# Attention block with layer norm and coupling-network feed-forward rounds

A Trainium2 kernel in raw Bass, and a series of changes to it. Each change is traced through the code, then its result is given.

The kernel runs 16 batches of attention and then six feed-forward half rounds over the stored states. In each batch the TensorE scores nine tiles into the PSUM tensors `S[0]` to `S[2]`, the ScalarE exponentiates them, and `weigh` accumulates the weighted values in `O`. The bank `M` is shared in turn by projections, transposes and the output projection, which ScalarE and VectorE read back. In the rounds, `dense1`, `dense2`, `dense3` and `spread_z` alternate with Gelu and Tanh passes on the ScalarE and state updates elsewhere. Each engine follows its own instruction stream, and counting semaphores order the streams.

## The inputs

The reference program's inputs, by name, type and shape:

~~~text
L0_attn_x: float32 [16, 256, 128]
L0_attn_Wq: float32 [128, 128]
L0_attn_Wk: float32 [32, 128]
L0_attn_Wv: float32 [32, 128]
L0_attn_Wg: float32 [32, 128]
L0_attn_Wo: float32 [128, 128]
L0_attn_q_gain: float32 [16]
L0_attn_lambda_param: float32 [16]
L0_ffn_cn_w1: float32 [128, 128]
L0_ffn_cn_b1: float32 [128]
L0_ffn_cn_w2: float32 [128, 64]
L0_ffn_cn_b2: float32 [64]
L0_ffn_cn_w3: float32 [64, 32]
L0_ffn_cn_b3: float32 [32]
L0_ffn_cn_w4: float32 [32, 1]
L0_ffn_cn_b4: float32 [1]
L0_ffn_gc_w1: float32 [128, 64]
L0_ffn_gc_b1: float32 [64]
L0_ffn_gc_w2: float32 [64, 32]
L0_ffn_gc_b2: float32 [32]
L0_ffn_gc_w3: float32 [32, 1]
L0_ffn_gc_b3: float32 [1]
L0_ffn_adaptive_range: float32 [1]
~~~

## The kernel

This version passes the check below. Parts that the changes do not touch are left out, as marked.

~~~python
import concourse.bass as bass
from concourse import mybir
from contextlib import ExitStack
F32 = mybir.dt.float32
BF16 = mybir.dt.bfloat16
I32 = mybir.dt.int32
ALU = mybir.AluOpType
ACT = mybir.ActivationFunctionType
AX = mybir.AxisListType
BATCH, SEQ, DIM = 16, 256, 128
HEADS, G, HD = 16, 4, 8
R = HEADS // G
HALF = HD // 2
T = SEQ // 128
KV = G * HD
QK = DIM + KV
PROJ = DIM + 3 * KV
SLOTS = 8
OUTROW = HALF + 1
PAD = 3 * OUTROW
VWIDTH = PAD + 32
SAFE_GAIN = 8.0
FUTURE = -1e30
CYCLES = 3
TOK = BATCH * SEQ
NEWTON = 2
ROOT_BITS = float(0x5F3759DF)
LN_EPS = 1e-5
TINY = 1e-15
RMS_EPS = 1.1920928955078125e-07
KINDS = [(0, 0), (0, 1), (1, 1)]
DIAGONAL = (0, 2)
PAIRS = G // 2
EDGE = 64
QUARTER = 32
PAST, LATE, MIDDLE = range(3)
TILES = ([(PAST, s, h) for s in range(2) for h in range(PAIRS)] + [(LATE, s, h) for s in range(2) for h in range(PAIRS)]
         + [(MIDDLE, None, None)])
TILE_BUFFER = (0, 1, 2, 0, 1, 2, 0, 1, 2)
TILE_BEFORE = (6, 7, 8, 0, 1, 2, 3, 4, 5)
MIX_PAD = OUTROW
MIX_WIDTH = MIX_PAD + 32
MIXES = 3
MIX_MIDDLE = 2
STORED_QUARTERS = ((0, 1, 2, 3), (3, 2, 1, 0))
TOKEN_QUARTERS = ((2, 1, 0, 3), (0, 1, 2, 3))
MASKS = 2 * 128 + 2 * EDGE + 128
BLOCKS = len(KINDS) * R * 2
# ... lines 49 to 57 left out
def block_of(tile, h, j, spread):
    c, m = divmod(j, 2)
    at = h * TOK // 2 + c * 4 * SEQ
    half = tile[:, at:at + 4 * SEQ]
    if spread:
        return half.rearrange("p (a m n) -> p m a n", a=2, m=2)[:, m, :, :]
    return half.rearrange("p (m a n) -> p m a n", a=2, m=2)[:, m, :, :]
def enters_spread(u):
    return u // 2 % 2 == 1
def leaves_spread(u):
    return not enters_spread(u)
def block_kernel(nc, A, out):
    ctx = ExitStack()
    with ctx:
        def sb(name, shape, dt=F32):
            return ctx.enter_context(nc.sbuf_tensor(name, shape, dt))
        def ps(name, shape, dt=F32):
            return ctx.enter_context(nc.psum_tensor(name, shape, dt))
        def sem(name):
            return ctx.enter_context(nc.semaphore(name))
# ... lines 78 to 119 left out
        NQ = T * R * 2 * G
        NK = T * 2 * G
# ... lines 122 to 149 left out
        X = sb("X", [128, TOK])
        Y = sb("Y", [128, TOK])
# ... lines 152 to 190 left out
        S = [ps(f"S{i}", [128, 2, R * 128]) for i in range(3)]
        O = ps("O", [128, R * 128])
        M = ps("M", [128, 512])
        MB, MA, MC = S[2][:, 0, :], S[2][:, 1, :], M[:, :]
        Z_BANKS = (MB, MA, O[:, :], MC)
        BACK_BANKS = (S[1][:, 0, :], S[1][:, 1, :], S[0][:, 0, :], S[0][:, 1, :], MB, MA, O[:, :], MC)
        def back_chunk(f, t):
            bank = BACK_BANKS[0 if f == 7 and t >= 2 else f]
            return bank[:, t * 128:(t + 1) * 128]
        TURN_BANKS = (O[:, :].bitcast(BF16), S[2][:, 1, :].bitcast(BF16))
        KEY_BANK = S[2][:, 0, :].bitcast(BF16)
        MAX_BANKS = (S[1][:, 0, :], S[1][:, 1, :])
        MAX_TURN_BANKS = tuple(bank.bitcast(BF16) for bank in MAX_BANKS)
        names = ("w_proj_loaded gain_loaded trig_loaded warm_ready key_gain_ready first_parts_ready ident_future_loaded w_out_loaded ffn_loaded tables_ready zeros_ready biases_halved "
                 "proj_done qkvg_ready gate_ready values_ready mixed_ready "
                 "square_done sum_sq_done sum_eps_done bits_step_done estimate_ready root_step_done rstd_ready turned_done rotated_done roped_done "
                 "part0_done rest1_done part1_done parts_ready gain_step_done bounded_ready ident16_ready own_loaded "
                 "middle_half_done block_part_done block_scored block_max_done max_step_done max_parts_ready "
                 "q0_turned_max q1_turned_max q0_ready_max q1_ready_max "
                 "q0_turned q1_turned k_turned q0_ready q1_ready k_ready qk_turned "
                 "o_ready o_turned rden_done heads_done heads_turned headsT_ready projected summed_done "
                 "stats_done moments_done var_eps_done ln_rstd_ready x1_ready x1_turned X0_ready xsum_ready "
                 "zeros_done powers_ready w_out_step_done gains_ready g1_done hg1_ready g2_done hg2_ready g3_done tanh_g_ready steady_done ratio_ready first_Y_loaded "
                 "h3_done gelu3_done "
# ... lines 215 to 244 left out
        def _(sp):
# ... lines 246 to 269 left out
            def swap_first(start, count):
                at = slice(start, start + 512)
                to_low, to_high, of_low, of_high = Y[0:64, at], Y[64:128, at], X0[0:64, at], X0[64:128, at]
                sp.wait_ge(n_["X0_ready"], count * 2)
                reach(sp, n_["first_Y_loaded"], (count - 1) * 32)
                sp.dma_start(to_low, of_high).then_inc(n_["first_Y_loaded"], 16)
                sp.dma_start(to_high, of_low).then_inc(n_["first_Y_loaded"], 16)
            def turn_parts(b):
                p = b % 2
                sp.wait_ge(n_["parts_ready"], b + 1)
                if b >= 2:
                    sp.wait_ge(scores_done[len(TILES) - 1], b - 1)
                sp.dma_start(qk[p][:, :, :], parts[:, :, :, :].rearrange("p u s d -> p (u s d)"), transpose=True)\
                  .then_inc(n_["qk_turned"], 16)
# ... lines 284 to 320 left out
        def _(pe):
            def project(b, p, half_b):
                reach(pe, n_["qkvg_ready"], b)
                reach(pe, n_["summed_done"], b - 3)
                pe.wait_ge(xT_loaded[p], (half_b + 1) * 16)
                for t in range(T):
                    mm = pe.matmul(M[:, t * PROJ:(t + 1) * PROJ], xT_in[p][:, t * 128:(t + 1) * 128], w_proj[:, :],
                                   start=True, stop=True)
                mm.then_inc(n_["proj_done"], 1)
# ... lines 330 to 362 left out
            def blocks_for_maximum(b, p):
                operands_turned(b)
                reach(pe, exp_done[7], b)
                for k, (kt, qt) in enumerate(KINDS):
                    for n in range(R * 2):
                        if k * R * 2 + n >= 2:
                            pe.wait_ge(n_["block_max_done"], b * BLOCKS + k * R * 2 + n - 1)
                        r, s = n // 2, n % 2
                        bank = MAX_BANKS[n % 2]
                        for g in range(G):
                            cols = bank[:, g * 128:(g + 1) * 128]
                            step = (k * R * 2 + n) * (G - 1) + g
                            if g > 0:
                                pe.wait_ge(n_["block_part_done"], b * BLOCKS * (G - 1) + step)
                            mm = pe.matmul(cols, qT[p][group_rows(g), qt, r, s, :], kT[p][group_rows(g), kt, s, :],
                                           start=True, stop=k not in DIAGONAL)
                            if k in DIAGONAL:
                                mm = pe.matmul(cols, ident16[:, :], future16[:, qt, :], start=False, stop=True)
                            mm.then_inc(n_["block_part_done" if g < G - 1 else "block_scored"], 1)
                for t in range(T):
                    turn_queries(b, t, "max_parts_ready", "turned_max", MAX_TURN_BANKS)
# ... lines 384 to 387 left out
            def past_scores(p, bank, s, h):
# ... lines 389 to 392 left out
                return mm
            def late_quarter(p, n, e):
                _, s, h = TILES[n]
                for t in range(T):
# ... lines 397 to 411 left out
            def late_mask(n):
                _, _, h = TILES[n]
                for t in range(T):
                    for j in range(2):
                        rows = halves((j + h) % 2)
                        edge = ident16[rows, rows].rearrange("p (e o n) -> p e o n", e=2, o=1).broadcast_to([EDGE, 2, R, QUARTER])
                        mm = pe.matmul(S[TILE_BUFFER[n]][halves(1 - t), j, t * 256:(t + 1) * 256], edge16[rows, t, :], edge,
                                       start=False, stop=True, skip_group_check=True)
                mm.then_inc(scores_done[n], 1)
            def middle_part(p, n, h):
                for s in range(2):
                    for t in range(T):
                        for j in range(2):
                            rows = group_rows(2 * h + j)
                            at = (2 * h + s) * 128
                            pe.matmul(S[TILE_BUFFER[n]][halves(t), j, at:at + 128], kT[p][rows, t, s, halves(t)],
                                      quarters(p, rows, t, s)[:, 1 + t], start=s == 0, stop=False, skip_group_check=True)
            def middle_mask(n, h):
                for j in range(2):
                    rows = halves(j)
                    quarter = ident16[rows, EDGE * j:EDGE * j + QUARTER].rearrange("p (o n) -> p o n", o=1)\
                        .broadcast_to([EDGE, 2 * R, QUARTER])
                    mm = pe.matmul(S[TILE_BUFFER[n]][:, j, h * 256:(h + 1) * 256], middle16[rows, :], quarter,
                                   start=False, stop=True, skip_group_check=True)
                return mm
            def bank_free(b, n):
                before = TILE_BEFORE[n]
                if before < n:
                    pe.wait_ge(exp_done[before], b + 1)
                else:
                    reach(pe, exp_done[before], b)
            def past_pair(b, p, n, general):
                if n == 0:
                    past_operands_turned(b)
                    if general:
                        pe.wait_ge(n_["q0_ready_max"], b + 1)
                        pe.wait_ge(n_["q1_ready_max"], b + 1)
                for m in (n, n + 1):
                    _, s, h = TILES[m]
                    bank_free(b, m)
                    past_scores(p, S[TILE_BUFFER[m]], s, h).then_inc(scores_done[m], 1)
            def late_pair(b, p, n):
                for m in (n, n + 1):
                    bank_free(b, m)
                for m in (n, n + 1):
                    late_quarter(p, m, 0)
                for m in (n, n + 1):
                    first_quarter(p, m)
                for m in (n, n + 1):
                    late_quarter(p, m, 1)
                for m in (n, n + 1):
                    late_mask(m)
            def middle_half(b, p, n, h):
                if h == 0:
                    bank_free(b, n)
                else:
                    pe.wait_ge(n_["middle_half_done"], b + 1)
                middle_part(p, n, h)
                middle_mask(n, h).then_inc(scores_done[n] if h == 1 else n_["middle_half_done"], 1)
            def weigh(b, p, m):
                if m == 0:
                    pe.wait_ge(n_["values_ready"], b + 1)
                    reach(pe, n_["o_ready"], b)
                if m == 2:
                    pe.wait_ge(n_["mixed_ready"], b + 1)
                for n in (2 * m, 2 * m + 1):
                    if n < len(TILES):
                        pe.wait_ge(exp_done[n], b + 1)
                s = m % 2
                if m < 2:
                    at = PAD - OUTROW * (2 + s)
                    for g in range(G):
                        mm = pe.matmul(O[32 * g:32 * g + 32, :], values[p][:, 0, g, s, at:at + 32], probs_past[:, s, g, :],
                                       start=m == 0, stop=False)
                elif m < 4:
                    for t in range(T):
                        for e in range(2):
                            to = 3 if e == 1 else 2 * t
                            for g in range(G):
                                if e == 1:
                                    at = PAD - OUTROW * (2 * t + s)
                                    weights = values[p][:, t, g, s, at:at + 32]
                                else:
                                    at = MIX_PAD - OUTROW * s
                                    weights = mixed[p][:, t, g, s, at:at + 32]
                                mm = pe.matmul(O[32 * g:32 * g + 32, :].rearrange("p (r n) -> p r n", r=R)[:, :, QUARTER * to:QUARTER * to + QUARTER],
                                               weights, probs_late[:, s, g, t * 256 + e * 128:t * 256 + e * 128 + 128],
                                               start=False, stop=False)
                else:
                    for s in range(2):
                        at = MIX_PAD - OUTROW * s
                        for g in range(G):
                            mm = pe.matmul(O[32 * g:32 * g + 32, :].rearrange("p (r n) -> p r n", r=R)[:, :, QUARTER:2 * QUARTER],
                                           mixed[p][:, MIX_MIDDLE, g, s, at:at + 32], probs_middle[:, g % 2, g // 2, s, :],
                                           start=False, stop=s == 1)
                mm.then_inc(pv_done[m], 1)
            def turn_outputs(b, project_more, bank=M):
                pe.wait_ge(n_["o_ready"], b + 1)
                reach(pe, n_["X0_ready"], b if not isinstance(b, int) or b < BATCH - 1 else b - 1)
                if project_more:
                    pe.wait_ge(n_["qkvg_ready"], b + 4)
                for r in range(R):
                    mm = pe.transpose(bank[:, r * 128:(r + 1) * 128], o_sb[:, r * 128:(r + 1) * 128], ident[:, :])
                mm.then_inc(n_["o_turned"], 1)
            def turn_heads(b, bank=M):
                pe.wait_ge(n_["heads_done"], b + 1)
                for t in range(T):
                    mm = pe.transpose(bank[:, t * 128:(t + 1) * 128], heads[:, t, :], ident[:, :])
                mm.then_inc(n_["heads_turned"], 1)
            def output_projection(b, bank=M):
                pe.wait_ge(n_["w_out_step_done"], 3)
                pe.wait_ge(n_["headsT_ready"], b + 1)
                for t in range(T):
                    mm = pe.matmul(bank[:, t * 128:(t + 1) * 128], headsT[:, t * 128:(t + 1) * 128], w_out[:, :],
                                   start=True, stop=True)
                mm.then_inc(n_["projected"], 1)
            def turn_x1(b, project_more, bank=M):
                pe.wait_ge(n_["x1_ready"], b + 1)
                reach(pe, n_["summed_done"], b + 1)
                if project_more:
                    pe.wait_ge(n_["qkvg_ready"], b + 5)
                for t in range(T):
                    mm = pe.transpose(bank[:, t * 128:(t + 1) * 128], x1[:, t, :], ident[:, :])
                mm.then_inc(n_["x1_turned"], 1)
            def attend(b, p, half_b, general):
                first, second, last = (isinstance(b, int) and b == n for n in (0, 1, BATCH - 1))
                project_more = not last and not (isinstance(b, int) and b == BATCH - 2)
                past_pair(b, p, 0, general)
                if not first and not second:
                    output_projection(b - 2)
                if not first:
                    weigh(b - 1, 1 - p, 3)
                    weigh(b - 1, 1 - p, 4)
                else:
                    project(2, 0, 1)
                    if not general:
                        turn_queries(0, 0)
                    pe.wait_ge(n_["k_ready"], 2)
                past_pair(b, p, 2, general)
                if project_more and not first:
                    project(b + 2, p, half_b + 1)
                if first:
                    operands_turned(0)
                weigh(b, p, 0)
                late_pair(b, p, 4)
                weigh(b, p, 1)
                if not first and not second:
                    turn_x1(b - 2, project_more)
                late_pair(b, p, 6)
                if not first:
                    turn_outputs(b - 1, project_more)
                middle_half(b, p, 8, 0)
                weigh(b, p, 2)
                if not first:
                    turn_heads(b - 1)
                middle_half(b, p, 8, 1)
                if general and not last:
                    blocks_for_maximum(b + 1, 1 - p)
            def attention(general):
                keep_awake(4)
                pe.wait_ge(n_["ident16_ready"], 2)
                pe.wait_ge(n_["first_parts_ready"], 1)
# ... lines 574 to 591 left out
            def dense1(u, h, first, *blocks):
                for j in blocks:
                    c = j // 2
                    if u == 0:
                        pe.wait_ge(exp_done[6 + c], BATCH)
                    elif c == 0:
                        pe.wait_ge(gelu2_done[j], u)
                    else:
                        pe.wait_ge(gelu1_done[1], u)
                    if not first:
                        pe.wait_ge(X_done[j], u - 1)
                    elif u == 1:
                        pe.wait_ge(n_["X0_ready"], (10, 12, BATCH, BATCH)[j])
                    mm = pe.matmul(S[c][:, j % 2, :], cn_w1[:, :], block_of(X0 if first else X, h, j, enters_spread(u)),
                                   start=True, stop=True)
                    if j % 2 == 1:
                        mm.then_inc(h1_done[c], 1)
            def dense2(u, c):
                pe.wait_ge(gelu1_done[c], u + 1)
                pe.wait_ge(gelu1_done[0], u + 1)
                bank = S[0][:, c, :]
                for j in range(2):
                    mm = pe.matmul(bank[64 * j:64 * j + 64, :], cn_w2[:, :], h1[:, (2 * c + j) * 512:(2 * c + j + 1) * 512],
                                   start=True, stop=True)
                mm.then_inc(h2_done[c], 1)
            def dense3(u):
                for c in range(2):
                    pe.wait_ge(gelu2_done[c], u + 1)
                for j in range(2):
                    reach(pe, tanh_done[j], u)
# ... lines 622 to 629 left out
            def spread_z(u):
# ... lines 631 to 634 left out
                else:
                    pe.wait_ge(n_["summed_done"], BATCH)
                    pe.wait_ge(n_["X0_ready"], BATCH - 1)
                if u < 2:
                    pe.wait_ge(n_["tanh_g_ready"], u + 1)
                for j in range(4):
                    rows = slice(32 * j, 32 * j + 32)
                    pe.matmul(Z_BANKS[j], cn_w4[rows, :], h3[rows, :], start=True, stop=True).then_inc(z_done[j], 1)
            def global_net(h, layer):
                bank = O
                if layer == 1:
                    if h == 1:
                        pe.wait_ge(tanh_done[2], 1)
                    pe.wait_ge(n_["xsum_ready"], 8 * (h + 1))
                    pe.matmul(bank[0:64, 0:8], gc_w1[:, :], xsum[:, 8 * h:8 * h + 8], start=True, stop=True).then_inc(n_["g1_done"], 1)
                elif layer == 2:
                    pe.wait_ge(n_["hg1_ready"], h + 1)
                    pe.matmul(bank[0:32, 0:8], gc_w2[:, :], hg1[:, :], start=True, stop=True).then_inc(n_["g2_done"], 1)
                else:
                    pe.wait_ge(n_["hg2_ready"], h + 1)
                    pe.matmul(bank[:, 0:8], gc_w3[:, :], hg2[:, :], start=True, stop=True).then_inc(n_["g3_done"], 1)
# ... lines 656 to 661 left out
                dense2(u, 0)
                dense2(u, 1)
            def chunk(tile, f, t):
                return block_of(tile, f // 4, f % 4, True)[:, t // 2, t % 2 * 128:t % 2 * 128 + 128]
            def turn_sums(f):
                pe.wait_ge(X_done[f], 2 * CYCLES - 1)
                pe.wait_ge((gelu1_done[1], gelu1_done[1], gelu2_done[0], gelu2_done[1])[f], 2 * CYCLES)
                for t in range(4):
                    mm = pe.transpose(back_chunk(f, t), chunk(X, f, t), ident[:, :])
                mm.then_inc(n_["turned_back"], 1)
            def turn_states(f):
                pe.wait_ge(tanh_done[f - 4], 2 * CYCLES)
                if f == 7:
                    pe.wait_ge(n_["result_ready"], 1)
# ... lines 676 to 679 left out
            def turn_product(f):
                pe.wait_ge(n_["gain_diag_ready"], 1)
                pe.wait_ge(cY_done[f - 4], 2 * CYCLES)
                for t in range(4):
                    whole = t == 3 or f == 7 and t == 1
                    mm = pe.matmul(back_chunk(f, t), cY[:, f - 4, t * 128:(t + 1) * 128], gain_diag[:, :], start=False, stop=whole)
                mm.then_inc(n_["turned_back"], 1)
            last_b = BATCH - 1
            output_projection(last_b - 1)
            weigh(last_b, last_b % 2, 3)
            weigh(last_b, last_b % 2, 4)
            pe.wait_ge(n_["ffn_loaded"], 16 * FFN_LOADS)
            dense1(0, 0, True, 0, 1)
            pe.wait_ge(exp_done[8], BATCH)
            turn_outputs(last_b, False, MB)
            turn_x1(last_b - 1, False, MC)
            dense1(0, 0, True, 2, 3)
            turn_heads(last_b, MA)
# ... lines 698 to 728 left out
        def _(act):
            def copy_projection(b, p):
                act.wait_ge(n_["proj_done"], b + 1)
                reach(act, n_["values_ready"], b - 1)
                act.activation(qkvg[p][:, :, :].rearrange("p t c -> p (t c)"), M[:, 0:T * PROJ], ACT.Copy)\
                   .then_inc(n_["qkvg_ready"], 1)
            def keep_x1(b, bank=M):
                at = b * SEQ
                act.wait_ge(n_["x1_turned"], b + 1)
                act.activation(X0[:, bass.ds(at, SEQ)], bank[:, 0:SEQ], ACT.Copy).then_inc(n_["X0_ready"], 1)
            def gate_tanh(b, p):
                act.wait_ge(n_["qkvg_ready"], b + 1)
                act.activation(gate[p][:, :, :], qkvg[p][:, :, QK + KV:PROJ], ACT.Tanh, scale=0.5)\
                   .then_inc(n_["gate_ready"], 1)
            def exponentials(b, n):
                kind, s, h = TILES[n]
                act.wait_ge(scores_done[n], b + 1)
                if n % 2 == 0:
                    reach(act, pv_done[n // 2], b)
                if kind == MIDDLE:
                    dst = probs_middle[:, :, :, :, :].rearrange("p j h s n -> p j (h s n)")
                else:
                    dst = (probs_past if kind == PAST else probs_late)[:, s, 2 * h:2 * h + 2, :]
                act.activation(dst, S[TILE_BUFFER[n]][:, :, :], ACT.Exp).then_inc(exp_done[n], 1)
            def copy_outputs(b):
                for done in pv_done:
                    act.wait_ge(done, b + 1)
                reach(act, n_["o_turned"], b)
                act.activation(o_sb[:, :], O[:, :], ACT.Copy).then_inc(n_["o_ready"], 1)
            def copy_heads(b, bank=M):
                act.wait_ge(n_["heads_turned"], b + 1)
                reach(act, n_["projected"], b)
                act.activation(headsT[:, :], bank[:, 0:T * 128], ACT.Copy).then_inc(n_["headsT_ready"], 1)
            def attend(b, p, half_b):
                first, second, last = (isinstance(b, int) and b == n for n in (0, 1, BATCH - 1))
                project_more = not last and not (isinstance(b, int) and b == BATCH - 2)
                exponentials(b, 0)
                exponentials(b, 1)
                if not first:
                    copy_outputs(b - 1)
                exponentials(b, 2)
                exponentials(b, 3)
                if project_more:
                    copy_projection(b + 2, p)
                exponentials(b, 4)
                if not first and not second:
                    keep_x1(b - 2)
                exponentials(b, 5)
                if project_more:
                    gate_tanh(b + 2, p)
                exponentials(b, 6)
                exponentials(b, 7)
                if not first:
                    copy_heads(b - 1)
                exponentials(b, 8)
            act.dma_start(gain[:, 0:HEADS], A["gain"]).then_inc(n_["gain_loaded"], 16)
            act.dma_start(trig[:, :, :, :], A["trig"]).then_inc(n_["trig_loaded"], 16)
# ... lines 786 to 803 left out
            def global_net(h, layer):
                bank = O
                act.wait_ge(n_[f"g{layer}_done"], h + 1)
                if layer == 1:
                    act.activation(hg1[:, :], bank[0:64, 0:8], ACT.Gelu, bias=gc_b1[:, :], scale=1.0 / SEQ).then_inc(n_["hg1_ready"], 1)
                elif layer == 2:
                    act.activation(hg2[:, :], bank[0:32, 0:8], ACT.Gelu, bias=gc_b2[:, :]).then_inc(n_["hg2_ready"], 1)
                else:
                    act.activation(tanh_g[:, 8 * h:8 * h + 8], bank[:, 0:8], ACT.Tanh, bias=gc_b3[:, 1:2], scale=0.5)\
                       .then_inc(n_["tanh_g_ready"], 1)
            def gelu1(u, c):
                act.wait_ge(h1_done[c], u + 1)
                if u >= 1:
                    act.wait_ge(h2_done[c], u)
                act.activation(h1[:, c * 1024:(c + 1) * 1024], S[c][:, :, :].rearrange("p s n -> p (s n)"),
                               ACT.Gelu, bias=cn_b1[:, :]).then_inc(gelu1_done[c], 1)
            def coupling_tanh(u, *blocks):
                for j in blocks:
                    act.wait_ge(z_done[j], u + 1)
                    if u >= 1:
                        act.wait_ge(cY_done[j], u)
                    act.activation(coup[:, j, :], Z_BANKS[j], ACT.Tanh, bias=cn_b4[:, 1:2], scale=0.5).then_inc(tanh_done[j], 1)
            def gelu2(u, c):
                act.wait_ge(h2_done[c], u + 1)
                if u >= 1:
                    act.wait_ge(n_["h3_done"], u)
                act.activation(h2[:, c * 512:(c + 1) * 512], S[0][:, c, :], ACT.Gelu, bias=cn_b2[:, :])\
                   .then_inc(gelu2_done[c], 1)
            def gelu3(u):
                act.wait_ge(n_["h3_done"], u + 1)
                if u >= 1:
                    for done in z_done:
                        act.wait_ge(done, u)
                act.activation(h3[:, :].rearrange("p (j n) -> p j n", j=2), S[2][:, :, 0:256], ACT.Gelu, bias=cn_b3[:, :])\
                   .then_inc(n_["gelu3_done"], 1)
            def half_cycle(u, h):
                gelu3(u - 1)
                gelu1(u, 0)
                coupling_tanh(u - 1, 0, 1, 2)
                gelu1(u, 1)
                gelu2(u, 0)
                coupling_tanh(u - 1, 3)
                gelu2(u, 1)
            def store_normalized(f, chunks=range(4)):
                act.wait_ge(n_["f_shift_done"], f + 1)
                if f >= 4:
# ... lines 850 to 882 left out
        def _(dve):
# ... lines 884 to 954 left out
            ROPE_PARTS = [(0, HEADS, t, t * R * 2 * G, R * 2) for t in range(T)] + [(HEADS, HEADS + G, t, NQ + t * 2 * G, 2) for t in range(T)]
            FIRST_UNITS, SECOND_UNITS, ALL_UNITS = (NQ // 2, NQ + NK), (0, NQ // 2), (0, NQ + NK)
            def normalize_queries(b, units=ALL_UNITS):
                dve.wait_ge(n_["rotated_done"], b + 1)
                dve.wait_ge(n_["rstd_ready"], b + 1)
                for lo, hi, t, at, n in ROPE_PARTS:
                    if units[0] <= at < units[1]:
                        last = dve.tensor_tensor(
                            roped[:, at:at + n * G, :].rearrange("p (n g) d -> p g n d", g=G),
                            rotated[:, t, lo * HD:hi * HD].rearrange("p (g n d) -> p g n d", g=G, d=HALF),
                            rstd[:, t, lo:hi, :].rearrange("p h s -> p (h s)").rearrange("p (g n o) -> p g n o", g=G, o=1)
                            .broadcast_to([128, G, n, HALF]), ALU.mult)
                last.then_inc(n_["roped_done"], 1)
            def split(b, units=ALL_UNITS):
                def slots(lo, n, a, b_, src):
                    dst = parts[:, a:b_, lo:lo + n, :]
                    src = src[:, a:b_, :].rearrange("p u (o d) -> p u o d", o=1)
                    return dst, (src.broadcast_to([128, b_ - a, n, HALF]) if n > 1 else src)
                A, N = units
                first, second = units == FIRST_UNITS, units == SECOND_UNITS
                Q, with_keys = min(N, NQ), N > NQ
                passes = b + 1 if first else b + 2
                dve.wait_ge(n_["roped_done"], passes)
                if isinstance(b, int) and b == 1:
                    dve.wait_ge(n_["q0_turned"], 1)
                elif not isinstance(b, int) or b > 1:
                    dve.wait_ge(n_["qk_turned"], (b - 1) * 16)
                dve.tensor_copy(*slots(0, 1, A, N, roped)).then_inc(n_["part0_done"], 1)
                dve.tensor_copy(*slots(1, 2, A, Q, roped))
                if with_keys:
                    dve.tensor_copy(*slots(4, 2, NQ, N, roped))
                dve.wait_ge(n_["part0_done"], passes)
                dve.tensor_tensor(rest1[:, A:N, :], roped[:, A:N, :], parts[:, A:N, 0, :], ALU.subtract).then_inc(n_["rest1_done"], 1)
                dve.wait_ge(n_["rest1_done"], passes)
                dve.tensor_copy(*slots(3, 1, A, N, rest1)).then_inc(n_["part1_done"], 1)
                dve.tensor_copy(*slots(4, 1, A, Q, rest1))
                if with_keys:
                    dve.tensor_copy(*slots(1, 1, NQ, N, rest1))
                dve.wait_ge(n_["part1_done"], passes)
                last = dve.tensor_tensor(parts[:, A:Q, 5, :], rest1[:, A:Q, :], parts[:, A:Q, 3, :], ALU.subtract)
                if with_keys:
                    last = dve.tensor_tensor(parts[:, NQ:N, 2, :], rest1[:, NQ:N, :], parts[:, NQ:N, 3, :], ALU.subtract)
                last.then_inc(n_["first_parts_ready" if first else "parts_ready"], 1)
            def keep_first_queries():
                dve.wait_ge(n_["q0_turned"], 1)
                dve.tensor_copy(qT[0][:, 0, :, :, :].rearrange("p r s n -> p (r s n)"), TURN_BANKS[0][:, :]).then_inc(n_["q0_ready"], 1)
            def gate_values(b, p):
                dve.wait_ge(n_["gate_ready"], b + 1)
                reach(dve, pv_done[3], b - 1)
                dve.scalar_tensor_tensor(out=values[p][:, :, :, :, PAD:PAD + HALF].rearrange("p t g s d -> p t (g s) d"),
                                         in0=gate[p][:, :, :].rearrange("p t (n d) -> p t n d", d=HALF), scalar=1.0,
                                         in1=qkvg[p][:, :, QK:QK + KV].rearrange("p t (n d) -> p t n d", d=HALF),
                                         op0=ALU.add, op1=ALU.mult)\
                   .then_inc(n_["values_ready"], 1)
            def copy_queries(b, p, t):
                dve.wait_ge(n_[f"q{t}_turned_max"], b + 1)
                dve.tensor_copy(qT[p][:, t, :, :, :].rearrange("p r s n -> p (r s n)"), MAX_TURN_BANKS[t][:, :])\
                   .then_inc(n_[f"q{t}_ready_max"], 1)
            def subtract_maximum(b, p):
                for k in range(len(KINDS)):
                    for n in range(R * 2):
                        dve.wait_ge(n_["block_scored"], b * BLOCKS + k * R * 2 + n + 1)
                        dve.tensor_reduce(block_max[:, k, n * G:(n + 1) * G], MAX_BANKS[n % 2].rearrange("p (g n) -> p g n", g=G),
                                          AX.X, ALU.max).then_inc(n_["block_max_done"], 1)
                dve.wait_ge(n_["block_max_done"], (b + 1) * BLOCKS)
                dve.tensor_scalar(row_max[:, 0:NQ // 2], block_max[:, 0, :], 1.0, None, ALU.mult)
                dve.tensor_tensor(row_max[:, NQ // 2:], block_max[:, 1, :], block_max[:, 2, :], ALU.max).then_inc(n_["max_step_done"], 1)
                dve.wait_ge(n_["max_step_done"], b * 6 + 1)
                dve.tensor_scalar(minus_max[:, :], row_max[:, :], -1.0, None, ALU.mult).then_inc(n_["max_step_done"], 1)
                slot = lambda d: parts[:, 0:NQ, 6, d]
                dve.wait_ge(n_["max_step_done"], b * 6 + 2)
                dve.tensor_copy(slot(0), minus_max[:, :]).then_inc(n_["max_step_done"], 1)
                dve.wait_ge(n_["max_step_done"], b * 6 + 3)
                dve.tensor_tensor(row_max[:, :], minus_max[:, :], slot(0), ALU.subtract).then_inc(n_["max_step_done"], 1)
                dve.wait_ge(n_["max_step_done"], b * 6 + 4)
                dve.tensor_copy(slot(1), row_max[:, :]).then_inc(n_["max_step_done"], 1)
                dve.wait_ge(n_["max_step_done"], b * 6 + 5)
                dve.tensor_tensor(minus_max[:, :], row_max[:, :], slot(1), ALU.subtract).then_inc(n_["max_step_done"], 1)
                dve.wait_ge(n_["max_step_done"], b * 6 + 6)
                dve.tensor_copy(slot(2), minus_max[:, :]).then_inc(n_["max_parts_ready"], 1)
                for t in range(T):
                    copy_queries(b, p, t)
                dve.memset(parts[:, 0:NQ, 6, 0:3], 0.0)
            def normalize_heads(b, bank=M):
                turned_o = bank[:, :].rearrange("p (n c) -> p n c", c=32)[:, :, 0:4 * OUTROW]\
                    .rearrange("p n (w c) -> p n w c", c=OUTROW)
                dve.wait_ge(n_["o_turned"], b + 1)
                dve.reciprocal(rden[:, :, :], turned_o[:, :, :, HALF]).then_inc(n_["rden_done"], 1)
                dve.wait_ge(n_["rden_done"], b + 1)
                for t in range(T):
                    last = dve.tensor_tensor(
                        heads[:, t, :].rearrange("p (n s d) -> p n s d", s=2, d=HALF),
                        turned_o[:, :, 2 * t:2 * t + 2, 0:HALF],
                        rden[:, :, 2 * t:2 * t + 2].rearrange("p n (s o) -> p n s o", o=1).broadcast_to([128, R * G, 2, HALF]),
                        ALU.mult)
                last.then_inc(n_["heads_done"], 1)
            def add_residual(b, p, half_b, bank=M):
                dve.wait_ge(n_["projected"], b + 1)
                dve.wait_ge(res_loaded[p], (half_b + 1) * 16)
                dve.tensor_tensor(summed[:, :, :].rearrange("p t d -> p (t d)"), bank[:, 0:T * 128],
                                  x_res[p][:, :, :].rearrange("p t d -> p (t d)"), ALU.add).then_inc(n_["summed_done"], 1)
            def output_moments(b):
                dve.wait_ge(n_["summed_done"], b + 1)
                for t in range(T):
                    last = dve.bn_stats(stats[:, t, :], summed[:, t, :])
                last.then_inc(n_["stats_done"], 1)
                reach_alone(dve, n_["stats_done"], b + 1, n_["zeros_ready"])
                for t in range(T):
                    last = dve.bn_aggr(moments[:, t, :], stats[:, t, :])
                last.then_inc(n_["moments_done"], 1)
# ... lines 1065 to 1071 left out
            def sum_x1(b):
                at = b * SEQ
                reach_alone(dve, n_["X0_ready"], b + 1, n_["zeros_ready"])
                dve.tensor_reduce(xsum[:, bass.ds(b, 1)], X0[:, bass.ds(at, SEQ)], AX.X, ALU.add).then_inc(n_["xsum_ready"], 1)
            def attend(b, p, half_b, general):
                first, second, last = (isinstance(b, int) and b == n for n in (0, 1, BATCH - 1))
                project_more = not last and not (isinstance(b, int) and b == BATCH - 2)
                if not first and not second:
                    normalize(b - 2)
                if project_more:
                    rotate(b + 2, p)
                if not first:
                    normalize_heads(b - 1)
                if not first and not second:
                    sum_x1(b - 2)
                if not last:
                    gate_values(b + 1, 1 - p)
                    if general:
                        subtract_maximum(b + 1, 1 - p)
                if not first:
                    add_residual(b - 1, 1 - p, half_b - (1 - p))
                if project_more:
                    normalize_queries(b + 2)
                if not first:
                    output_moments(b - 1)
                if project_more:
                    split(b + 2)
            def output_weights():
                dve.wait_ge(n_["w_out_loaded"], 64)
                dve.tensor_scalar(mix[:, 0:1], lam[:, :], sel_s[:, 1:2], sel_s[:, 0:1], ALU.mult, ALU.add)
                dve.tensor_scalar(mix[:, 1:2], lam[:, :], sel_s[:, 2:3], sel_s[:, 0:1], ALU.mult, ALU.add).then_inc(n_["w_out_step_done"], 1)
                dve.wait_ge(n_["w_out_step_done"], 1)
                dve.tensor_scalar(w_out[:, :], w_o1[:, :], mix[:, 0:1], None, ALU.mult).then_inc(n_["w_out_step_done"], 1)
                dve.wait_ge(n_["w_out_step_done"], 2)
                dve.scalar_tensor_tensor(out=w_out[:, :], in0=w_o0[:, :], scalar=mix[:, 1:2], in1=w_out[:, :],
                                         op0=ALU.mult, op1=ALU.add).then_inc(n_["w_out_step_done"], 1)
            def attention(general):
                square_sums(0, 0)
                estimate_root(0)
# ... lines 1111 to 1176 left out
            def add_states(j):
                block = lambda tile: block_of(tile, 0, j, leaves_spread(2 * CYCLES - 4))
                dve.wait_ge(X_done[j], 2 * CYCLES - 3)
                dve.tensor_tensor(block(X0), block(X0), block(X), ALU.add).then_inc(n_["sums_ready"], 1)
            def half_cycle(u, h):
# ... lines 1182 to 1201 left out
            last_b = BATCH - 1
            coupling_gains()
            normalize(last_b - 1)
            normalize_heads(last_b, MB)
            sum_x1(last_b - 1)
            add_residual(last_b, 1, BATCH // 2 - 1, MA)
            output_moments(last_b)
            normalize(last_b)
            sum_x1(last_b)
            steady_ratio(0)
            half_cycle(0, 0)
            steady_ratio(1)
            half_cycle(1, 1)
# ... lines 1215 to 1241 left out
        def _(pool):
# ... lines 1243 to 1292 left out
            def mix_values(b, p):
# ... lines 1294 to 1302 left out
                last.then_inc(n_["mixed_ready"], 1)
            def attend(b, p, half_b):
                first, last = (isinstance(b, int) and b == n for n in (0, BATCH - 1))
                refine_more = not last and not (isinstance(b, int) and b == BATCH - 2)
# ... lines 1307 to 1328 left out
FFN_LOADS = 17
ORDER, TOKENS = ([128 * t + QUARTER * e + n for t in range(T) for e in quarters[t] for n in range(QUARTER)]
# ... lines 1331 to 1362 left out
def kernel(**inputs):
# ... lines 1364 to 1366 left out
    I = {k.replace("L0_attn_", "").replace("L0_ffn_", ""): np.asarray(v) for k, v in inputs.items()}
# ... lines 1368 to 1373 left out
    col = lambda a, n: np.tile(a.reshape(-1, 1), (n, 1))
    arrays = dict(
# ... lines 1376 to 1379 left out
        cn_w1=I["cn_w1"], cn_w2=I["cn_w2"], cn_w3=I["cn_w3"], cn_w4=np.broadcast_to(np.tile(I["cn_w4"].reshape(32, 1), (4, 1)), (128, 128)),
# ... lines 1381 to 1386 left out
    aps = {k: nc.dram_tensor(f"in_{k}", v.shape, mybir.dt.from_np(v.dtype), kind="ExternalInput").ap()
           for k, v in arrays.items()}
    out = nc.dram_tensor("out", (TOK, DIM), F32, kind="ExternalOutput").ap()
# ... lines 1390 to 1393 left out
~~~

## The check

Each version is built for the chip and then run in the instruction-level simulator with its race detector on. The run must end, and the outputs must be finite and agree with the reference within bounds. A version can fail by a data race (a PSUM bank conflict among them), a semaphore race, a deadlock, NaN or inf, wrong values, a read of memory that it has not written, or a refusal by the build. The simulator fills memory that was never written with NaN and refuses most reads of bytes that still belong to an earlier tile.

## Change 1, to the kernel above

This one passes the check and is taken as given; a later change starts from it.

~~~diff
--- before.py
+++ after.py
@@ -597,20 +597,21 @@
                     elif c == 0:
                         pe.wait_ge(gelu2_done[j], u)
                     else:
-                        pe.wait_ge(gelu1_done[1], u)
+                        pe.wait_ge(gelu1_done[1], 2 * u)
                     if not first:
                         pe.wait_ge(X_done[j], u - 1)
                     elif u == 1:
                         pe.wait_ge(n_["X0_ready"], (10, 12, BATCH, BATCH)[j])
                     mm = pe.matmul(S[c][:, j % 2, :], cn_w1[:, :], block_of(X0 if first else X, h, j, enters_spread(u)),
                                    start=True, stop=True)
-                    if j % 2 == 1:
+                    if j > 0:
                         mm.then_inc(h1_done[c], 1)
             def dense2(u, c):
-                pe.wait_ge(gelu1_done[c], u + 1)
                 pe.wait_ge(gelu1_done[0], u + 1)
                 bank = S[0][:, c, :]
                 for j in range(2):
+                    if c == 1:
+                        pe.wait_ge(gelu1_done[1], 2 * u + j + 1)
                     mm = pe.matmul(bank[64 * j:64 * j + 64, :], cn_w2[:, :], h1[:, (2 * c + j) * 512:(2 * c + j + 1) * 512],
                                    start=True, stop=True)
                 mm.then_inc(h2_done[c], 1)
@@ -811,12 +812,17 @@
                 else:
                     act.activation(tanh_g[:, 8 * h:8 * h + 8], bank[:, 0:8], ACT.Tanh, bias=gc_b3[:, 1:2], scale=0.5)\
                        .then_inc(n_["tanh_g_ready"], 1)
+            def gelu1_halves(u):
+                act.wait_ge(h2_done[1], u)
+                for j in (2, 3):
+                    act.wait_ge(h1_done[1], 2 * u + j - 1)
+                    act.activation(h1[:, j * 512:(j + 1) * 512], S[1][:, j - 2, :], ACT.Gelu, bias=cn_b1[:, :]).then_inc(gelu1_done[1], 1)
             def gelu1(u, c):
-                act.wait_ge(h1_done[c], u + 1)
+                act.wait_ge(h1_done[c], (u + 1) * (c + 1))
                 if u >= 1:
                     act.wait_ge(h2_done[c], u)
                 act.activation(h1[:, c * 1024:(c + 1) * 1024], S[c][:, :, :].rearrange("p s n -> p (s n)"),
-                               ACT.Gelu, bias=cn_b1[:, :]).then_inc(gelu1_done[c], 1)
+                               ACT.Gelu, bias=cn_b1[:, :]).then_inc(gelu1_done[c], c + 1)
             def coupling_tanh(u, *blocks):
                 for j in blocks:
                     act.wait_ge(z_done[j], u + 1)
@@ -840,7 +846,7 @@
                 gelu3(u - 1)
                 gelu1(u, 0)
                 coupling_tanh(u - 1, 0, 1, 2)
-                gelu1(u, 1)
+                gelu1_halves(u)
                 gelu2(u, 0)
                 coupling_tanh(u - 1, 3)
                 gelu2(u, 1)
~~~

## Change 2, on top of change 1

~~~diff
--- before.py
+++ after.py
@@ -666,7 +666,7 @@
                 return block_of(tile, f // 4, f % 4, True)[:, t // 2, t % 2 * 128:t % 2 * 128 + 128]
             def turn_sums(f):
                 pe.wait_ge(X_done[f], 2 * CYCLES - 1)
-                pe.wait_ge((gelu1_done[1], gelu1_done[1], gelu2_done[0], gelu2_done[1])[f], 2 * CYCLES)
+                pe.wait_ge((gelu1_done[1], gelu1_done[1], gelu2_done[0], gelu2_done[1])[f], (4 if f < 2 else 2) * CYCLES)
                 for t in range(4):
                     mm = pe.transpose(back_chunk(f, t), chunk(X, f, t), ident[:, :])
                 mm.then_inc(n_["turned_back"], 1)
~~~

The change raises the `gelu1_done[1]` count that `turn_sums` awaits for `f` below 2 from `2 * CYCLES` to `4 * CYCLES`, leaving the `gelu2_done` counts as they were. Two things are to be checked: whether `gelu1_done[1]` reaches `4 * CYCLES` exactly when the last read of `S[1]` has finished, and whether `gelu2_done` still counts one per round for the other two values of `f`.

In the version it starts from, `gelu1_halves` runs two activations a round, each adding 1 to `gelu1_done[1]`, and a whole-width `gelu1(u, 1)` adds `c + 1`, which is 2. Rounds 0 to 5, `2 * CYCLES` of them, therefore end at 12 = `4 * CYCLES`, added when the last activation of round 5 completes. Through `BACK_BANKS`, `f` 0 and 1 write `S[1][:, 0, :]` and `S[1][:, 1, :]`, which that round's Gelu reads. ScalarE's queue is a strict FIFO, so at 12 both halves have been read.

The twelfth count needs `h1_done[1]` at 12 and `h2_done[1]` at 5, that is, blocks 2 and 3 of `dense1(5)` and `dense2(4, 1)`. Counted once per round, 6 named the same pass with the same needs, so the larger number adds no new dependence.

`gelu2` still ends in `.then_inc(gelu2_done[c], 1)`, and `half_cycle` calls it once per `c`. Six rounds give 6. `f` 2 and 3 write `S[0][:, 0, :]` and `S[0][:, 1, :]`, read last by `gelu2(5, 0)` and `gelu2(5, 1)`, so those counts still cover their banks.

Verdict: it passes the check.

Result: the version passed the check.

## Change 3, to the kernel above

~~~diff
--- before.py
+++ after.py
@@ -205,7 +205,7 @@
                  "proj_done qkvg_ready gate_ready values_ready mixed_ready "
                  "square_done sum_sq_done sum_eps_done bits_step_done estimate_ready root_step_done rstd_ready turned_done rotated_done roped_done "
                  "part0_done rest1_done part1_done parts_ready gain_step_done bounded_ready ident16_ready own_loaded "
-                 "middle_half_done block_part_done block_scored block_max_done max_step_done max_parts_ready "
+                 "block_part_done block_scored block_max_done max_step_done max_parts_ready "
                  "q0_turned_max q1_turned_max q0_ready_max q1_ready_max "
                  "q0_turned q1_turned k_turned q0_ready q1_ready k_ready qk_turned "
                  "o_ready o_turned rden_done heads_done heads_turned headsT_ready projected summed_done "
@@ -461,13 +461,12 @@
                     late_quarter(p, m, 1)
                 for m in (n, n + 1):
                     late_mask(m)
-            def middle_half(b, p, n, h):
-                if h == 0:
-                    bank_free(b, n)
-                else:
-                    pe.wait_ge(n_["middle_half_done"], b + 1)
-                middle_part(p, n, h)
-                middle_mask(n, h).then_inc(scores_done[n] if h == 1 else n_["middle_half_done"], 1)
+            def middle_tile(b, p, n):
+                bank_free(b, n)
+                for h in range(PAIRS):
+                    middle_part(p, n, h)
+                    mm = middle_mask(n, h)
+                mm.then_inc(scores_done[n], 1)
             def weigh(b, p, m):
                 if m == 0:
                     pe.wait_ge(n_["values_ready"], b + 1)
@@ -537,34 +536,32 @@
                 first, second, last = (isinstance(b, int) and b == n for n in (0, 1, BATCH - 1))
                 project_more = not last and not (isinstance(b, int) and b == BATCH - 2)
                 past_pair(b, p, 0, general)
-                if not first and not second:
-                    output_projection(b - 2)
                 if not first:
-                    weigh(b - 1, 1 - p, 3)
                     weigh(b - 1, 1 - p, 4)
-                else:
-                    project(2, 0, 1)
+                if project_more:
+                    project(b + 2, p, half_b + 1)
+                if first:
                     if not general:
                         turn_queries(0, 0)
                     pe.wait_ge(n_["k_ready"], 2)
                 past_pair(b, p, 2, general)
-                if project_more and not first:
-                    project(b + 2, p, half_b + 1)
                 if first:
                     operands_turned(0)
                 weigh(b, p, 0)
                 late_pair(b, p, 4)
-                weigh(b, p, 1)
                 if not first and not second:
                     turn_x1(b - 2, project_more)
+                weigh(b, p, 1)
                 late_pair(b, p, 6)
                 if not first:
                     turn_outputs(b - 1, project_more)
-                middle_half(b, p, 8, 0)
                 weigh(b, p, 2)
+                middle_tile(b, p, 8)
                 if not first:
                     turn_heads(b - 1)
-                middle_half(b, p, 8, 1)
+                weigh(b, p, 3)
+                if not first:
+                    output_projection(b - 1)
                 if general and not last:
                     blocks_for_maximum(b + 1, 1 - p)
             def attention(general):
@@ -685,8 +682,6 @@
                     mm = pe.matmul(back_chunk(f, t), cY[:, f - 4, t * 128:(t + 1) * 128], gain_diag[:, :], start=False, stop=whole)
                 mm.then_inc(n_["turned_back"], 1)
             last_b = BATCH - 1
-            output_projection(last_b - 1)
-            weigh(last_b, last_b % 2, 3)
             weigh(last_b, last_b % 2, 4)
             pe.wait_ge(n_["ffn_loaded"], 16 * FFN_LOADS)
             dense1(0, 0, True, 0, 1)
@@ -767,16 +762,16 @@
                 if not first:
                     copy_outputs(b - 1)
                 exponentials(b, 2)
-                exponentials(b, 3)
                 if project_more:
                     copy_projection(b + 2, p)
+                exponentials(b, 3)
                 exponentials(b, 4)
                 if not first and not second:
                     keep_x1(b - 2)
                 exponentials(b, 5)
+                exponentials(b, 6)
                 if project_more:
                     gate_tanh(b + 2, p)
-                exponentials(b, 6)
                 exponentials(b, 7)
                 if not first:
                     copy_heads(b - 1)
@@ -1053,7 +1048,6 @@
                 dve.wait_ge(res_loaded[p], (half_b + 1) * 16)
                 dve.tensor_tensor(summed[:, :, :].rearrange("p t d -> p (t d)"), bank[:, 0:T * 128],
                                   x_res[p][:, :, :].rearrange("p t d -> p (t d)"), ALU.add).then_inc(n_["summed_done"], 1)
-            def output_moments(b):
                 dve.wait_ge(n_["summed_done"], b + 1)
                 for t in range(T):
                     last = dve.bn_stats(stats[:, t, :], summed[:, t, :])
@@ -1082,20 +1076,21 @@
                     rotate(b + 2, p)
                 if not first:
                     normalize_heads(b - 1)
+                if not last:
+                    gate_values(b + 1, 1 - p)
+                if general:
+                    if not first:
+                        add_residual(b - 1, 1 - p, half_b - (1 - p))
+                    if not last:
+                        subtract_maximum(b + 1, 1 - p)
+                if project_more:
+                    normalize_queries(b + 2)
+                if not first and not general:
+                    add_residual(b - 1, 1 - p, half_b - (1 - p))
+                if project_more:
+                    split(b + 2)
                 if not first and not second:
                     sum_x1(b - 2)
-                if not last:
-                    gate_values(b + 1, 1 - p)
-                    if general:
-                        subtract_maximum(b + 1, 1 - p)
-                if not first:
-                    add_residual(b - 1, 1 - p, half_b - (1 - p))
-                if project_more:
-                    normalize_queries(b + 2)
-                if not first:
-                    output_moments(b - 1)
-                if project_more:
-                    split(b + 2)
             def output_weights():
                 dve.wait_ge(n_["w_out_loaded"], 64)
                 dve.tensor_scalar(mix[:, 0:1], lam[:, :], sel_s[:, 1:2], sel_s[:, 0:1], ALU.mult, ALU.add)
@@ -1205,7 +1200,6 @@
             normalize_heads(last_b, MB)
             sum_x1(last_b - 1)
             add_residual(last_b, 1, BATCH // 2 - 1, MA)
-            output_moments(last_b)
             normalize(last_b)
             sum_x1(last_b)
             steady_ratio(0)
~~~

The change merges the two middle halves into `middle_tile` without `middle_half_done`, moves projections, `weigh` and `output_projection` within `attend`, and folds `output_moments` into `add_residual`. Two things are to be checked: whether the second pair's `start=True` matmuls may follow the first pair's into the same banks without a semaphore wait, and whether each new writer of `M` follows the last reader without a cycle of waits.

`S[2][:, j, :]` holds `R * 128` = 512 fp32 columns, one 2 KiB bank, and tile 8 uses `S[2]`. With `rows = group_rows(2 * h + j)`, bank 0 receives group 0 when `h` is 0 (columns 0 to 255) and group 2 when `h` is 1 (columns 256 to 511), both on partitions `halves(t)`. A group holds `SLOTS` × `HALF` = 32 rows of `kT`, so the two stationary operands lie in different row tiles. The Trainium skill, "PSUM — Partial Sum Buffer", states that TensorE writes from different row tiles of one tiling mode into one bank and quadrant collide.

In `middle_tile`, `bank_free(b, n)` awaits only `exp_done[5]`. After `middle_part(p, n, 0)` and `middle_mask(n, 0)` are issued, group 2's `start=True` matmul enters bank 0 with no wait on group 0's. This happens already in batch 0.

The writers of `M` are ordered: `project(b + 2)` awaits `summed_done` at `b - 1`, `turn_x1` `qkvg_ready` (`summed_done` where no projection runs), `turn_outputs` `X0_ready`, `turn_heads` `heads_done`, `output_projection` `headsT_ready`. `add_residual` precedes `subtract_maximum`, as `output_projection` precedes `blocks_for_maximum` on the PE, so no circle forms there. The two pairs race in `S[2]`.

Verdict: it fails with a data race.

Result: the version failed with a data race.

~~~text
PsumBankConflict: PSUM bank conflict (core 0): PE WRITE(S2) and the earlier PE WRITE(S2) both use PSUM bank 4, partitions 0-31, and nothing orders them: the earlier instruction is PE instruction #143 and engine PE is only synchronized with PE instructions through #86. PSUM collision: two Tensor Engine matmuls from different row tiles (stationary operands at SBUF partitions 0 and 64, tiling mode 32x64) write the same PSUM bank quadrant (partitions 0-63 and 0-63) without ordering. The PE array runs different row tiles of one tiling mode concurrently; on trn2 this is NRT error 1004 (PSUM_COLLISION) at 4 or more fp32 columns per matmul and silently wrong sums at 1-2 columns. Order the two with a semaphore wait, or put them on different banks. (neuron-cc's scheduler fences such pairs, in a pass concourse does not run; Tile serializes the accesses to each PSUM bank.)
[cut]
~~~

## Change 4, on top of change 2

~~~diff
--- before.py
+++ after.py
@@ -597,7 +597,7 @@
                     elif c == 0:
                         pe.wait_ge(gelu2_done[j], u)
                     else:
-                        pe.wait_ge(gelu1_done[1], 2 * u)
+                        pe.wait_ge(gelu1_done[1], u)
                     if not first:
                         pe.wait_ge(X_done[j], u - 1)
                     elif u == 1:
~~~

The change lowers the `gelu1_done[1]` count that `dense1` awaits before writing `S[1]` from `2 * u` to `u`. Two things are to be checked: whether both activations of the previous round have read `S[1]` before `dense1` overwrites either half, and whether the waits that precede `dense1(u)` in the PE's instruction order, such as those of `dense2(u - 1, 1)`, together establish that.

Each round adds 2 to `gelu1_done[1]`, so both activations of round `u - 1` have finished only at `2 * u`. The new wait in `dense1` asks for `u`. At `u` = 4 it asks for 4, a count that round 1 already brings, while `S[1]` last held round 3's blocks. Taken alone, this line does not cover the reads of `S[1][:, 0, :]` and `S[1][:, 1, :]`.

On the PE a round closes with the printed calls `dense2(u, 0)` and `dense2(u, 1)`, and `dense1(u)` follows `dense2(u - 1, 1)` in that stream. That call runs `pe.wait_ge(gelu1_done[1], 2 * u + j + 1)` for round `u - 1`, so it awaits `2 * u - 1` and then `2 * u`. At u = 4 these are 7 and 8, and 8 is added when the second activation of round 3 completes. The PE passes its waits in program order, so no later matmul starts before 8.

Block 1 shows the same order: it awaits `gelu2_done[1]` at `u`, and `gelu2(u - 1, 1)` had awaited `h2_done[1]` from `dense2(u - 1, 1)`. Both halves are read before either is overwritten, and a lower count cannot block.

Verdict: it passes the check.

Result: the version passed the check.

## Change 5, to the kernel above

This one passes the check and is taken as given; a later change starts from it.

~~~diff
--- before.py
+++ after.py
@@ -537,34 +537,33 @@
                 first, second, last = (isinstance(b, int) and b == n for n in (0, 1, BATCH - 1))
                 project_more = not last and not (isinstance(b, int) and b == BATCH - 2)
                 past_pair(b, p, 0, general)
-                if not first and not second:
-                    output_projection(b - 2)
                 if not first:
-                    weigh(b - 1, 1 - p, 3)
                     weigh(b - 1, 1 - p, 4)
-                else:
-                    project(2, 0, 1)
+                if project_more:
+                    project(b + 2, p, half_b + 1)
+                if first:
                     if not general:
                         turn_queries(0, 0)
                     pe.wait_ge(n_["k_ready"], 2)
                 past_pair(b, p, 2, general)
-                if project_more and not first:
-                    project(b + 2, p, half_b + 1)
                 if first:
                     operands_turned(0)
                 weigh(b, p, 0)
                 late_pair(b, p, 4)
-                weigh(b, p, 1)
                 if not first and not second:
                     turn_x1(b - 2, project_more)
+                weigh(b, p, 1)
                 late_pair(b, p, 6)
+                middle_half(b, p, 8, 0)
                 if not first:
                     turn_outputs(b - 1, project_more)
-                middle_half(b, p, 8, 0)
+                middle_half(b, p, 8, 1)
                 weigh(b, p, 2)
                 if not first:
                     turn_heads(b - 1)
-                middle_half(b, p, 8, 1)
+                weigh(b, p, 3)
+                if not first:
+                    output_projection(b - 1)
                 if general and not last:
                     blocks_for_maximum(b + 1, 1 - p)
             def attention(general):
@@ -685,8 +684,6 @@
                     mm = pe.matmul(back_chunk(f, t), cY[:, f - 4, t * 128:(t + 1) * 128], gain_diag[:, :], start=False, stop=whole)
                 mm.then_inc(n_["turned_back"], 1)
             last_b = BATCH - 1
-            output_projection(last_b - 1)
-            weigh(last_b, last_b % 2, 3)
             weigh(last_b, last_b % 2, 4)
             pe.wait_ge(n_["ffn_loaded"], 16 * FFN_LOADS)
             dense1(0, 0, True, 0, 1)
@@ -767,16 +764,16 @@
                 if not first:
                     copy_outputs(b - 1)
                 exponentials(b, 2)
-                exponentials(b, 3)
                 if project_more:
                     copy_projection(b + 2, p)
+                exponentials(b, 3)
                 exponentials(b, 4)
                 if not first and not second:
                     keep_x1(b - 2)
                 exponentials(b, 5)
+                exponentials(b, 6)
                 if project_more:
                     gate_tanh(b + 2, p)
-                exponentials(b, 6)
                 exponentials(b, 7)
                 if not first:
                     copy_heads(b - 1)
@@ -1053,7 +1050,6 @@
                 dve.wait_ge(res_loaded[p], (half_b + 1) * 16)
                 dve.tensor_tensor(summed[:, :, :].rearrange("p t d -> p (t d)"), bank[:, 0:T * 128],
                                   x_res[p][:, :, :].rearrange("p t d -> p (t d)"), ALU.add).then_inc(n_["summed_done"], 1)
-            def output_moments(b):
                 dve.wait_ge(n_["summed_done"], b + 1)
                 for t in range(T):
                     last = dve.bn_stats(stats[:, t, :], summed[:, t, :])
@@ -1082,20 +1078,21 @@
                     rotate(b + 2, p)
                 if not first:
                     normalize_heads(b - 1)
+                if not last:
+                    gate_values(b + 1, 1 - p)
+                if general:
+                    if not first:
+                        add_residual(b - 1, 1 - p, half_b - (1 - p))
+                    if not last:
+                        subtract_maximum(b + 1, 1 - p)
+                if project_more:
+                    normalize_queries(b + 2)
+                if not first and not general:
+                    add_residual(b - 1, 1 - p, half_b - (1 - p))
+                if project_more:
+                    split(b + 2)
                 if not first and not second:
                     sum_x1(b - 2)
-                if not last:
-                    gate_values(b + 1, 1 - p)
-                    if general:
-                        subtract_maximum(b + 1, 1 - p)
-                if not first:
-                    add_residual(b - 1, 1 - p, half_b - (1 - p))
-                if project_more:
-                    normalize_queries(b + 2)
-                if not first:
-                    output_moments(b - 1)
-                if project_more:
-                    split(b + 2)
             def output_weights():
                 dve.wait_ge(n_["w_out_loaded"], 64)
                 dve.tensor_scalar(mix[:, 0:1], lam[:, :], sel_s[:, 1:2], sel_s[:, 0:1], ALU.mult, ALU.add)
@@ -1205,7 +1202,6 @@
             normalize_heads(last_b, MB)
             sum_x1(last_b - 1)
             add_residual(last_b, 1, BATCH // 2 - 1, MA)
-            output_moments(last_b)
             normalize(last_b)
             sum_x1(last_b)
             steady_ratio(0)
~~~

## Change 6, on top of change 2

~~~diff
--- before.py
+++ after.py
@@ -604,14 +604,13 @@
                         pe.wait_ge(n_["X0_ready"], (10, 12, BATCH, BATCH)[j])
                     mm = pe.matmul(S[c][:, j % 2, :], cn_w1[:, :], block_of(X0 if first else X, h, j, enters_spread(u)),
                                    start=True, stop=True)
-                    if j > 0:
+                    if j % 2 == 1:
                         mm.then_inc(h1_done[c], 1)
             def dense2(u, c):
+                pe.wait_ge(gelu1_done[c], u + 1)
                 pe.wait_ge(gelu1_done[0], u + 1)
                 bank = S[0][:, c, :]
                 for j in range(2):
-                    if c == 1:
-                        pe.wait_ge(gelu1_done[1], 2 * u + j + 1)
                     mm = pe.matmul(bank[64 * j:64 * j + 64, :], cn_w2[:, :], h1[:, (2 * c + j) * 512:(2 * c + j + 1) * 512],
                                    start=True, stop=True)
                 mm.then_inc(h2_done[c], 1)
@@ -646,7 +645,7 @@
                 if layer == 1:
                     if h == 1:
                         pe.wait_ge(tanh_done[2], 1)
-                    pe.wait_ge(n_["xsum_ready"], 8 * (h + 1))
+                    pe.wait_ge(n_["X0_ready"], 8 * (h + 1))
                     pe.matmul(bank[0:64, 0:8], gc_w1[:, :], xsum[:, 8 * h:8 * h + 8], start=True, stop=True).then_inc(n_["g1_done"], 1)
                 elif layer == 2:
                     pe.wait_ge(n_["hg1_ready"], h + 1)
~~~

The change returns `dense1` to one `h1_done[c]` increment per pair of blocks, gives `dense2` a single `gelu1_done[c]` wait, and makes layer 1 of `global_net` await `X0_ready` instead of `xsum_ready`. Two things are to be checked: whether `h1_done[1]` reaches the counts that `gelu1` and `gelu1_halves` await, and whether `X0_ready` at `8 * (h + 1)` implies that the columns of `xsum` are written.

With `if j % 2 == 1:`, `dense1` increments `h1_done[1]` only behind block 3, once per round. The ScalarE still counts two: `gelu1(0, 1)` awaits `(u + 1) * (c + 1)` = 2. `dense1(0)` brings 1.

The second increment belongs to block 3 of `dense1(1)`. For `c` = 1 that block first awaits `gelu1_done[1]` at `2 * u` = 2. The whole pass adds its 2 only after running. So the Gelu waits for `h1_done[1]` at 2, the matmul that would raise it waits for `gelu1_done[1]` at 2, and only that Gelu raises this. ScalarE's FIFO holds everything behind it, so the PE may park even before that matmul, at a wait for a later ScalarE instruction.

`xsum` is written by VectorE's `sum_x1`, which itself awaits `X0_ready`. ScalarE's `keep_x1` raises `X0_ready` without touching `xsum`, so 16 does not cover the last columns. That second fault, at `h` = 1, lies behind `tanh_done[2]`, which needs `dense2(0, 1)` and so `gelu1_done[1]` at 1 and the Gelu stream past round 0's pass. The circle closes first.

Verdict: it deadlocks.

Result: the version deadlocked.

~~~text
DeadlockException: Deadlock detected!
simulate(): machine quiescent with 25 timeline(s) still parked — deadlock:
  core 0 I-210: parked on SemWait { wait: SyncWait { sync_type: semaphore, id: 166, ant_name: Some("X0_ready"), wait_mode: sem_ge_imm, wait_value: Some(16), wait_reg: None }, receive_overhead_ns: 0 }
  core 0 I-4646: parked on DeviceAcquire { device: Engine { engine: PE, component: WAIT_STAGE }, role: OTHER, parts: DeviceParts { mask: 65535, mode: 0 } }
  core 0 I-4646: parked on SemWait { wait: SyncWait { sync_type: semaphore, id: 157, ant_name: Some("headsT_ready"), wait_mode: sem_ge_imm, wait_value: Some(16), wait_reg: None }, receive_overhead_ns: 29 }
  core 0 I-4647: parked on DeviceAcquire { device: Engine { engine: PE, component: WAIT_STAGE }, role: OTHER, parts: DeviceParts { mask: 65535, mode: 0 } }
[cut]
~~~

## Change 7, on top of change 5

~~~diff
--- before.py
+++ after.py
@@ -458,16 +458,13 @@
                 for m in (n, n + 1):
                     first_quarter(p, m)
                 for m in (n, n + 1):
-                    late_quarter(p, m, 1)
-                for m in (n, n + 1):
                     late_mask(m)
-            def middle_half(b, p, n, h):
-                if h == 0:
-                    bank_free(b, n)
-                else:
-                    pe.wait_ge(n_["middle_half_done"], b + 1)
-                middle_part(p, n, h)
-                middle_mask(n, h).then_inc(scores_done[n] if h == 1 else n_["middle_half_done"], 1)
+            def middle_tile(b, p, n):
+                bank_free(b, n)
+                for h in range(PAIRS):
+                    middle_part(p, n, h)
+                    mm = middle_mask(n, h)
+                mm.then_inc(scores_done[n], 1)
             def weigh(b, p, m):
                 if m == 0:
                     pe.wait_ge(n_["values_ready"], b + 1)
@@ -554,11 +551,10 @@
                     turn_x1(b - 2, project_more)
                 weigh(b, p, 1)
                 late_pair(b, p, 6)
-                middle_half(b, p, 8, 0)
                 if not first:
                     turn_outputs(b - 1, project_more)
-                middle_half(b, p, 8, 1)
                 weigh(b, p, 2)
+                middle_tile(b, p, 8)
                 if not first:
                     turn_heads(b - 1)
                 weigh(b, p, 3)
~~~

The change removes the `late_quarter(p, m, 1)` calls from `late_pair` and replaces the two `middle_half` calls with one `middle_tile` placed after `weigh(b, p, 2)`. Two things are to be checked: whether every column of the late tiles that `exponentials` reads holds its scores before `late_mask` adds to it, and whether `middle_tile` may write both pairs into the same banks without waiting on `middle_half_done`.

`exponentials` reads each late tile whole, and `weigh` uses `probs_late` columns for `e` 0 and 1. `late_pair` now calls `late_quarter` only with `e` 0, so the scores of `late_quarter(p, m, 1)` are never formed, while `late_mask` still runs with `start=False`. That is a fault of values. Tiles 4 to 7 reuse buffers 1, 2, 0, 1, which `exponentials` read whole for tiles 0 to 3, so their banks hold finite older scores, and the final comparison would show it.

`middle_tile` comes sooner, in batch 0. Tile 8 uses `S[2]`, and each `S[2][:, j, :]` is one bank of 512 fp32 columns. In `middle_part`, group `2 * h + j` writes bank `j`: bank 0 takes group 0 at columns 0 to 255, then group 2 at 256 to 511, on the same `halves(t)` partitions. Groups occupy 32 rows each (`SLOTS` × `HALF`), hence different row tiles of one tiling mode, which the Trainium skill, "PSUM — Partial Sum Buffer", says collide in one bank and quadrant.

No wait stands between them: `middle_mask(n, 0)` is issued and not awaited, and `bank_free` concerns `exp_done[5]`. Group 0's and group 2's writes are unordered, a race.

Verdict: it fails with a data race.

Result: the version failed with a data race.

~~~text
PsumBankConflict: PSUM bank conflict (core 0): PE WRITE(S2) and the earlier PE WRITE(S2) both use PSUM bank 4, partitions 0-31, and nothing orders them: the earlier instruction is PE instruction #127 and engine PE is only synchronized with PE instructions through #78. PSUM collision: two Tensor Engine matmuls from different row tiles (stationary operands at SBUF partitions 0 and 64, tiling mode 32x64) write the same PSUM bank quadrant (partitions 0-63 and 0-63) without ordering. The PE array runs different row tiles of one tiling mode concurrently; on trn2 this is NRT error 1004 (PSUM_COLLISION) at 4 or more fp32 columns per matmul and silently wrong sums at 1-2 columns. Order the two with a semaphore wait, or put them on different banks. (neuron-cc's scheduler fences such pairs, in a pass concourse does not run; Tile serializes the accesses to each PSUM bank.)
[cut]
~~~
